# A change to a kernel

A Trainium2 kernel in Tile. Each change is traced through the code before it is run; then its result is given, and at the end why.

## The inputs

From the reference program:

~~~python
kernel_name = 'mk_gnn_preln_d1_gnn_r8_e49cb8'
_drawn_inputs = setup_inputs
def setup_inputs(seed: int=0):
    np.random.seed(seed)
    _w = jnp.asarray
    def _rec_inputs():
        import jax
        import jax.numpy as jnp
        _gk = jax.random.key(seed)
        x = -0.0003713 + 1 * jax.random.normal(jax.random.fold_in(_gk, 1), (6250, 256), jnp.float32)
        src = jax.random.randint(jax.random.fold_in(_gk, 2), (100000,), 0, 6250, jnp.int32)
        dst = jax.random.randint(jax.random.fold_in(_gk, 3), (100000,), 0, 6250, jnp.int32)
        _o = jnp.argsort(dst, stable=True)
        src = src[_o]
        dst = dst[_o]
        return (x, src, dst)
    x, src, dst = _rec_inputs()
    def _L0_gnn_setup():
        import jax, jax.numpy as jnp
        import numpy as np
        N = 6250
        E = 100000
        C = 256
        NOUT = 64
        NL = 4
        def _glorot(key, shape):
            fan_in, fan_out = (shape[-2], shape[-1])
            lim = np.sqrt(6.0 / (fan_in + fan_out)).astype(np.float32)
            return jax.random.uniform(key, shape, jnp.float32, -lim, lim)
        key = jax.random.key(seed)
        ks = jax.random.split(key, 16)
        inp = {'x': jax.random.normal(ks[0], (N, C), jnp.float32), 'src': jax.random.randint(ks[1], (E,), 0, N, jnp.int32), 'dst': jax.random.randint(ks[2], (E,), 0, N, jnp.int32), 'W1s': _glorot(ks[3], (NL - 1, C, C)), 'b1s': jax.random.normal(ks[4], (NL - 1, C), jnp.float32) * 0.01, 'W2s': _glorot(ks[5], (NL - 1, C, C)), 'b2s': jax.random.normal(ks[6], (NL - 1, C), jnp.float32) * 0.01, 'W3s': _glorot(ks[7], (NL - 1, C, C)), 'b3s': jax.random.normal(ks[8], (NL - 1, C), jnp.float32) * 0.01, 'cW1': _glorot(ks[9], (C, C)), 'cb1': jax.random.normal(ks[10], (C,), jnp.float32) * 0.01, 'cW2': _glorot(ks[11], (C, NOUT)), 'cb2': jax.random.normal(ks[12], (NOUT,), jnp.float32) * 0.01, 'cW3': _glorot(ks[13], (NOUT, C)), 'cb3': jax.random.normal(ks[14], (C,), jnp.float32) * 0.01}
        return inp
    _L0_gnn_all = _L0_gnn_setup()
    _L0_gnn_in = {k: v for k, v in _L0_gnn_all.items() if k in ('W1s', 'b1s', 'W2s', 'b2s', 'W3s', 'b3s', 'cW1', 'cb1', 'cW2', 'cb2', 'cW3', 'cb3')}
    del _L0_gnn_all
    return {'x': x, 'src': src, 'dst': dst, 'L0_gnn_W1s': _L0_gnn_in['W1s'], 'L0_gnn_b1s': _L0_gnn_in['b1s'], 'L0_gnn_W2s': _L0_gnn_in['W2s'], 'L0_gnn_b2s': _L0_gnn_in['b2s'], 'L0_gnn_W3s': _L0_gnn_in['W3s'], 'L0_gnn_b3s': _L0_gnn_in['b3s'], 'L0_gnn_cW1': _L0_gnn_in['cW1'], 'L0_gnn_cb1': _L0_gnn_in['cb1'], 'L0_gnn_cW2': _L0_gnn_in['cW2'], 'L0_gnn_cb2': _L0_gnn_in['cb2'], 'L0_gnn_cW3': _L0_gnn_in['cW3'], 'L0_gnn_cb3': _L0_gnn_in['cb3']}
def setup_inputs(seed=0):
    import zlib
    import numpy as np
    out = dict(_drawn_inputs(seed))
    spreads = {}
    factors = {'x': 36.531,
     'L0_gnn_b1s': 64.0,
     'L0_gnn_b2s': 39.015,
     'L0_gnn_b3s': 29.823,
     'L0_gnn_cb1': 200.0,
     'L0_gnn_cb2': 200.0,
     'L0_gnn_cb3': 200.0}
    for name, (base, spread) in spreads.items():
        noise = np.random.default_rng([zlib.crc32(name.encode()), seed]).standard_normal(out[name].shape)
        drawn = base * np.exp(spread * noise) if base else spread * noise
        out[name] = jnp.asarray(drawn.astype(out[name].dtype))
    for name, factor in factors.items():
        out[name] = (out[name] * factor).astype(out[name].dtype)
    return out
~~~

## The kernel

This version passes the check below. Parts that the changes do not touch are left out, as marked.

~~~python
from contextlib import ExitStack
import concourse.bass as bass
import concourse.tile as tile
from concourse import mybir
from concourse.masks import make_identity
from concourse._compat import with_exitstack
F32 = mybir.dt.float32
I32 = mybir.dt.int32
U8 = mybir.dt.uint8
F32R = mybir.dt.float32r
BF16 = mybir.dt.bfloat16
AF = mybir.ActivationFunctionType
OP = mybir.AluOpType
PSUM = bass.MemoryType.PSUM
DRAM = bass.MemoryType.DRAM
P = 128
# ... lines 17 to 36 left out
):
    nc = tc.nc
    N, C = x.shape
    (E,) = src.shape
    NLAYER = W1s.shape[0]
    NOUT = cW2.shape[1]
    EPS = 1e-5
    KC = C // P
    NT = -(-N // P)
    LAST = N - (NT - 1) * P
    EC = -(-E // P)
    NB = NT + 1
# ... lines 49 to 55 left out
    dram = ctx.enter_context(tc.tile_pool(name="dram", bufs=1, space=DRAM))
# ... lines 57 to 73 left out
    def rows_io(ap, t0, n, sb, load):
        whole = n if t0 + n < NT or LAST == P else n - 1
        if whole:
            d = ap[t0 * P:(t0 + whole) * P, :].rearrange("(t p) c -> p t c", p=P)
            s = sb[:, :whole, :]
            nc.sync.dma_start(out=s if load else d, in_=d if load else s)
        if whole < n:
            d = ap[(t0 + whole) * P:N, :]
            s = sb[:LAST, whole, :]
            nc.sync.dma_start(out=s if load else d, in_=d if load else s)
# ... lines 84 to 91 left out
        for t0, n in groups:
# ... lines 93 to 107 left out
    with tc.tile_pool(name="prep", bufs=1) as prep, tc.tile_pool(
        name="norm", bufs=2
    ) as norm, tc.tile_pool(
        name="prep_ps", bufs=2, space=PSUM
    ) as pps, tc.tile_pool(name="prep_ps1", bufs=1, space=PSUM) as pps1:
# ... lines 113 to 142 left out
        ones_row = prep.tile([P, EC], F32, name="ones_row")
        nc.vector.memset(ones_row, 1.0)
        before_i = prep.tile([P, P], I32, name="before_i")
        nc.gpsimd.iota(before_i, pattern=[[1, P]], base=0, channel_multiplier=-1)
        before = prep.tile([P, P], F32, name="before")
        nc.vector.tensor_scalar(before, before_i, 0.0, None, op0=OP.is_gt)
        iota_t = prep.tile([P, NSLOT], F32, name="iota_t")
        nc.gpsimd.iota(iota_t, pattern=[[1, NSLOT]], base=0, channel_multiplier=0,
                       allow_small_or_imprecise_dtypes=True)
        eq = prep.tile([P, NB, EC], U8, name="eq")
        cnt = prep.tile([P, NB], F32, name="cnt")
        for b in range(NB):
            nc.vector.tensor_scalar(eq[:, b, :], hi, float(b), None, op0=OP.is_equal,
# ... lines 156 to 158 left out
        tiles_i = prep.tile([P, NB], I32, name="tiles_i")
        nc.vector.tensor_scalar(tiles_i, tot, float(P - 1), None, op0=OP.add)
        nc.vector.tensor_scalar(tiles_i, tiles_i, 7, None, op0=OP.arith_shift_right)
        tiles = prep.tile([P, NB], F32, name="tiles")
        nc.vector.tensor_copy(tiles, tiles_i)
        ends = prep.tile([P, NB], F32, name="ends")
        nc.vector.tensor_tensor_scan(ends, ones_row[:, :NB], tiles, 0.0, op0=OP.mult, op1=OP.add)
        base = prep.tile([P, NB], F32, name="base")
        nc.vector.tensor_sub(base, ends, tiles)
        nc.vector.tensor_scalar(base, base, float(P), -1.0, op0=OP.mult, op1=OP.add)
        prior = pps1.tile([P, NB], F32, name="prior")
        nc.tensor.matmul(prior, before, cnt, start=True, stop=True)
# ... lines 171 to 173 left out
        tt_i = prep.tile([P, 1], I32, name="tt_i")
        nc.vector.tensor_scalar(tt_i[:NB], tot_t[:NB], float(P - 1), None, op0=OP.add)
        nc.vector.tensor_scalar(tt_i[:NB], tt_i[:NB], 7, None, op0=OP.arith_shift_right)
        tt = prep.tile([P, 1], F32, name="tt")
        nc.vector.tensor_copy(tt[:NB], tt_i[:NB])
        start_t = pps1.tile([P, 1], F32, name="tot_t")
        nc.tensor.matmul(start_t[:NB], before[:NB, :NB], tt[:NB], start=True, stop=True)
        first = prep.tile([P, 1], F32, name="first")
        nc.vector.tensor_copy(first[:NB], start_t[:NB])
        begun = prep.tile([P, NSLOT], F32, name="begun")
        nc.vector.tensor_scalar(begun[:NT], iota_t[:NT], first[:NT, 0:1], None, op0=OP.is_ge)
        for s in range(0, NSLOT, 512):
# ... lines 186 to 188 left out
            nc.vector.tensor_scalar(off[:, s:s + w], row[:, :w], -1.0, float(C),
                                    op0=OP.add, op1=OP.mult)
        rank = prep.tile([P, EC], F32, name="rank")
        nc.vector.memset(rank, 0.0)
        for b in range(NB):
            run = pps.tile([P, EC], F32, name="run")
            nc.vector.tensor_tensor_scan(run, ones_row, eq[:, b, :], base[:, b:b + 1],
                                         op0=OP.mult, op1=OP.add)
            nc.vector.copy_predicated(rank, eq[:, b, :], run)
        slot = prep.tile([P, EC], I32, name="slot")
        nc.vector.tensor_copy(slot, rank)
        lane = prep.tile([P, EC], I32, name="lane")
        nc.vector.tensor_scalar(lane, slot, P - 1, None, op0=OP.bitwise_and)
        nc.vector.tensor_scalar(slot, slot, 7, None, op0=OP.arith_shift_right)
        addr = prep.tile([P, EC], I32, name="addr")
        nc.vector.scalar_tensor_tensor(addr, lane, float(NSLOT), slot, op0=OP.mult, op1=OP.add)
        scatters = []
        for c in range(EC):
# ... lines 207 to 212 left out
            tc.declare_no_dep(st.ins, group="scatter", reason="each edge has a slot of its own")
            tc.add_to_no_dep_group("scatter", st.ins)
            scatters.append(st.ins)
        norm_relu(norm)
        held = prep.tile([P, NSLOT], I32, name="held")
        ld = nc.sync.dma_start(out=held, in_=slots.rearrange("(p t) one -> p (t one)", p=P))
        for st in scatters:
            tc.add_manual_dep(
                ld.ins, st.name,
                mybir.DependencyInfo(mybir.DependencyClass.Sync, mybir.DependencyReason.DATA),
                reason="the scatters don't wait for each other",
            )
        nc.vector.tensor_scalar(idx, held, 7, None, op0=OP.arith_shift_right)
        held_lo = prep.tile([P, NSLOT], I32, name="held_lo")
# ... lines 227 to 247 left out
    for l in range(NLAYER):
        layers.append((
# ... lines 250 to 257 left out
    work = ctx.enter_context(tc.tile_pool(name="work", bufs=2))
    gath = ctx.enter_context(tc.tile_pool(name="gath", bufs=24))
    hots = ctx.enter_context(tc.tile_pool(name="hots", bufs=AHEAD + 4))
    ps_e = ctx.enter_context(tc.tile_pool(name="ps_e", bufs=3, space=PSUM))
    ps_m = ctx.enter_context(tc.tile_pool(name="ps_m", bufs=5, space=PSUM))
    def aggregate(table):
        rows, hot, at = {}, {}, {}
        def ready(j):
            rows[j] = gath.tile([P, C], F32, name="rows")
            nc.gpsimd.indirect_dma_start(
                out=rows[j], out_offset=None, in_=table[:, :],
# ... lines 269 to 272 left out
        with tc.manual_schedule(engines={mybir.EngineType.DVE}):
            for j in range(AHEAD):
                ready(j)
            for j in range(NTILE):
# ... lines 277 to 284 left out
                nc.tensor.matmul(sums, hot.pop(j), rows.pop(j), start=True, stop=True)
# ... lines 286 to 298 left out
    def mlp(weights, mid, table):
        w1, b1, w2, b2, w3, b3 = weights
        for t0, n in groups:
# ... lines 302 to 311 left out
            if table is None:
# ... lines 313 to 316 left out
            for i in range(0, n, 2):
                m = min(2, n - i)
                ps = ps_m.tile([P, 2, C], F32, name="ps")
                for q in range(m):
                    cols = slice((i + q) * P, (i + q + 1) * P)
                    if table is None:
# ... lines 323 to 327 left out
                if table is None:
# ... lines 329 to 332 left out
            if table is None:
                rows_io(out, t0, n, o, False)
            else:
                rows_io(table, t0, n, acc3[:, t0:t0 + n, :], False)
# ... lines 337 to 362 left out
):
    nc = tc.nc
    N, C = x.shape
    (E,) = src.shape
    NLAYER = W1s.shape[0]
    NOUT = cW2.shape[1]
    EPS = 1e-5
    KC = C // P
    NT = -(-N // P)
    LAST = N - (NT - 1) * P
    GD = 4
    NSUB = 2 * NT
    GSUB = 64 // GD
    HW = NT * GD
    STEP = 64
    assert NT <= STEP and STEP * GD <= 256
    W = 512
    AHEAD = 3
    BATCH = 4
    Q = P // 4
    T = 16
# ... lines 384 to 387 left out
    CH = 7
    assert NT % CH == 0
    EB = -(-E // P)
    NEAR = 10 * P
    EC = 892
    FULL = 112
    REST = E - FULL * EC
    assert NSUB < P and 96 <= FULL < P and FULL % 16 == 0 and 0 < REST <= EC - P
# ... lines 396 to 406 left out
    assert sorted(made) == sorted(place_of) and sum(gone[-3]) == panels[0][0] and gone[-2] == panels[-1] and all(n == gone[0][1] for _, n in gone[:-1]) and sorted(
# ... lines 408 to 414 left out
    assert sorted(b for o in over for b in o) == sorted(own) and max(map(len, over)) == 4
# ... lines 416 to 418 left out
    dram = ctx.enter_context(tc.tile_pool(name="dram", bufs=1, space=DRAM))
# ... lines 420 to 426 left out
    idx = const.tile([P, left[NQ]], I32, name="idx")
    late_at = const.tile([P, NO], I32, name="late_at")
    late_ends = const.tile([P, NO, 2], I32, name="late")
# ... lines 430 to 440 left out
    ends_d = dram.tile([1, 2 * (E + P)], I32, name="ends_d")
    w31d = [dram.tile([P, (KC + 1) * C], F32, name=f"w31_{l}") for l in range(NLAYER)]
    mats = [dram.tile([P, NT // CH, n, CH * P], U8, name=f"mat{p}") for p, (_, n) in enumerate(stock)]
    def rows_io(ap, t0, n, sb, load, queue=nc.sync):
        done = []
        whole = n if t0 + n < NT or LAST == P else n - 1
        if whole:
            d = ap[t0 * P:(t0 + whole) * P, :].rearrange("(t p) c -> p t c", p=P)
            s = sb[:, :whole, :]
            done.append(queue.dma_start(out=s if load else d, in_=d if load else s))
        if whole < n:
            for r0, r1 in ((0, LAST // 16 * 16), (LAST // 16 * 16, LAST)):
                d = ap[(t0 + whole) * P + r0:(t0 + whole) * P + r1, :]
                s = sb[r0:r1, whole, :]
                done.append(queue.dma_start(out=s if load else d, in_=d if load else s))
        return done
# ... lines 457 to 461 left out
    def load_biases(pool):
        R = 3 * NLAYER + 2
        rows = pool.tile([R, C], F32, name="brows", bufs=1)
        nc.gpsimd.memset(rows, 0.0)
        r = 0
        for ap in (b1s, cb1, b2s, b3s, cb2):
            n, c = ap.shape if len(ap.shape) == 2 else (1, ap.shape[0])
            nc.sync.dma_start(out=rows[r:r + n, :c], in_=ap if len(ap.shape) == 2
                                else ap.rearrange("(o c) -> o c", o=1))
            if c < P:
                nc.sync.dma_start(out=rows[r:r + n, c:2 * c], in_=ap.rearrange("(o c) -> o c", o=1))
            r += n
        bias = const.tile([P, KC, R], F32, name="bias")
        def turn():
            ps = ps_m.tile([P, W], F32, name="ps")
            for k in range(KC):
                nc.tensor.transpose(ps[:, k * R:(k + 1) * R], rows[:, k * P:(k + 1) * P],
                                    ident[:R, :R])
            return lambda: nc.scalar.copy(bias, ps[:, :KC * R].rearrange("p (k r) -> p k r", k=KC))
        n = NLAYER + 1
        return turn, ([bias[:, :, l] for l in range(n)],
                      [bias[:, :, n + l] for l in range(NLAYER)] + [bias[:, :, R - 1]],
                      [bias[:, :, n + NLAYER + l] for l in range(NLAYER)])
    def fused(pool, w3_aps, w1_aps, turn, b3):
# ... lines 486 to 490 left out
        yield
        def turn_w3(k, box):
# ... lines 493 to 495 left out
            return lambda: nc.scalar.copy(box["w3t"][:, k, :], ps[:, :C])
        def times(i, l, box):
# ... lines 498 to 503 left out
            return lambda: nc.scalar.copy(box["w"][:, i, :], ps[:, :C])
# ... lines 505 to 510 left out
        for l in range(NLAYER):
            box = dict(w3=w3, w1=w1)
            box["w3t"] = pool.tile([P, KC, C], F32, name="w3t", bufs=1)
            yield
            shut()
            open_copies.extend(turn_w3(k, box) for k in range(KC))
            yield
            shut()
            w3 = left_of(l + 1)
            box["w"] = pool.tile([P, KC + 1, C], F32, name="w31", bufs=1)
            open_copies.extend(times(i, l, box) for i in range(KC))
            yield
            shut()
            open_copies.append(times(KC, l, box))
            w1 = right_of(l + 1)
# ... lines 526 to 532 stand in the diff
            tc.add_manual_dep(
                ins.ins, what[0],
                mybir.DependencyInfo(mybir.DependencyClass.Sync,
                                     mybir.DependencyReason.DATA),
                reason=reason,
            )
    def ask(n):
        for _ in range(min(n, len(asks))):
            to, e, at = asks.pop(0)
# ... lines 542 to 545 left out
            after(got, "edges are asked for a few at a time")
    def look(pool):
# ... lines 548 to 551 left out
        assert FR < FP and (EB - FR * FC) % (FP - FR) == 0 and (EB - FR * FC) // (FP - FR) <= FC
        firsts_i = pool.tile([P, FC], I32, name="firsts_i", bufs=1)
        nc.vector.memset(firsts_i, FAR)
        with nc.allow_non_contiguous_dma(reason="each tile's first destination"):
# ... lines 556 to 559 left out
        lows = pool.tile([P, NSUB], F32, name="near", bufs=1)
        nc.gpsimd.iota(lows, pattern=[[64, NSUB]], base=0, channel_multiplier=0,
                       allow_small_or_imprecise_dtypes=True)
        R = FULL + 1
# ... lines 564 to 566 left out
        run = pool.tile([P, EC + 1], I32, name="run", bufs=1)
        srcs = pool.tile([P, EC], I32, name="srcs", bufs=1)
        nc.vector.memset(run[96:], FAR)
        nc.gpsimd.memset(srcs[96:], 0)
        for e, to, m in ((dst, run, EC + 1), (src, srcs, EC)):
            nc.scalar.dma_start(out=to[:FULL, :m], in_=bass.AP(tensor=e.tensor, offset=e.offset,
                                                              ap=[[EC, FULL], [1, m]]))
            nc.scalar.dma_start(out=to[FULL:R, :REST],
                                in_=e[FULL * EC:E].rearrange("(o e) -> o e", o=1))
        yield
        low = pool.tile([P, 1], F32, name="low", bufs=1)
        nc.gpsimd.iota(low, pattern=[[0, 1]], base=0, channel_multiplier=64,
# ... lines 579 to 598 left out
        for c in range(FC):
            nc.tensor.matmul(ps[:NSUB, 0:1], under[:FP, c, :], ones[:FP, 0:1], start=(c == 0),
                             stop=(c == FC - 1))
        def store(to, of, rest):
            of = of.rearrange("p e t -> p (e t)")
            cut = 2 * FULL * EC
            nc.scalar.dma_start(out=to[0:1, :cut].rearrange("o (p x) -> (o p) x", p=FULL),
                                in_=of[:FULL])
# ... lines 607 to 619 stand in the diff
        nc.vector.tensor_scalar(at[:NSUB], at[:NSUB], 0.0, float(E - NEAR), op0=OP.max, op1=OP.min)
        at_i = pool.tile([P, 1], I32, name="at_i", bufs=1)
        nc.vector.tensor_copy(at_i[:NSUB], at[:NSUB])
        near_i = pool.tile([P, NEAR], I32, name="near_i", bufs=1)
        nc.gpsimd.indirect_dma_start(
# ... lines 625 to 630 stand in the diff
        yield
        names = pool.tile([P, NO, 4], F32, name="names", bufs=1)
        nc.gpsimd.memset(names, float(NSUB))
        for k, o in enumerate(over):
            nc.gpsimd.iota(names[:, k, :len(o)], pattern=[[1, len(o)]], base=o[0],
                           channel_multiplier=0, allow_small_or_imprecise_dtypes=True)
        lane = pool.tile([P, 1], F32, name="lane", bufs=1)
        nc.gpsimd.iota(lane, pattern=[[0, 1]], base=0, channel_multiplier=1,
                       allow_small_or_imprecise_dtypes=True)
        place_i = pool.tile([P, NQ, PW], I32, name="hi", bufs=1)
        for q, (b, _) in enumerate(gone):
            nc.gpsimd.iota(place_i[:, q, :], pattern=[[1, PW]], base=T * b, channel_multiplier=0)
        halves = pool.tile([P, 3], I32, name="halves", bufs=1)
        nc.gpsimd.iota(halves[:, 0:1], pattern=[[0, 1]], base=0, channel_multiplier=1)
        nc.vector.tensor_scalar(halves[:, 1:2], halves[:, 0:1], 1, None, op0=OP.arith_shift_right)
# ... lines 646 to 649 left out
        nc.vector.tensor_copy(block, halves[:, 1:2])
        nc.vector.tensor_scalar(since, halves[:, 1:2], float(T), None, op0=OP.mult)
        nc.vector.tensor_scalar(even, halves[:, 2:3], -1.0, 1.0, op0=OP.mult, op1=OP.add)
        for q, (b, _) in enumerate(gone):
            nc.gpsimd.iota(place[:, q:q + 1], pattern=[[0, 1]], base=T * P * b,
                           channel_multiplier=P, allow_small_or_imprecise_dtypes=True)
        node = pool.tile([P, GSUB, NSUB - S0], F32, name="chunk", bufs=1)
        nc.gpsimd.iota(node, pattern=[[STEP * GD, GSUB], [STEP * 64, NSUB - S0]],
# ... lines 658 to 667 stand in the diff
        starts = pool.tile([NSUB, GSUB], I32, name="starts", bufs=1)
        under = junk.rearrange("p (q e) -> p q e", q=GSUB + 1)
        shape = [NSUB, GSUB + 1, NEAR // FINE]
        nc.vector.tensor_tensor(under[:NSUB], near[:NSUB, None, ::FINE].to_broadcast(shape),
                                steps[:NSUB, :, None].to_broadcast(shape), OP.is_lt)
        rough = pool.tile([P, GSUB + 1], F32, name="rough", bufs=1)
        nc.vector.tensor_reduce(rough[:NSUB], under[:NSUB], axis=mybir.AxisListType.X, op=OP.add)
        nc.vector.tensor_scalar(rough[:NSUB], rough[:NSUB], float(FINE), float(-FINE), op0=OP.mult,
# ... lines 676 to 678 left out
        nc.vector.tensor_scalar(starts, rough[:NSUB, :GSUB], float(E - P), 2.0, op0=OP.min,
                                op1=OP.mult)
        parts_of = [(0, 6), (6, 6), (12, 4)]
        assert sum(n for _, n in parts_of) == GSUB
        taken = {}
        def windows(i):
            q0, n = parts_of[i]
            w = taken[i] = pool.tile([P, n, P, 2], F32, name="split", bufs=2)
            for q in range(n):
                asks.append((w[:NSUB, q].rearrange("p e t -> p (e t)"), split_d,
# ... lines 689 to 691 left out
        yield
        for i in range(len(EXACT)):
            nc.scalar.activation(junk2[:NSUB], near[:NSUB], AF.Sign, bias=edge[:NSUB, i:i + 1],
                                 accum_out=less[:NSUB, i:i + 1])
            if i != 1:
                yield
        nc.vector.tensor_scalar(less[:NSUB], less[:NSUB], -0.5, float(NEAR // 2), op0=OP.mult,
                                op1=OP.add)
        nc.vector.tensor_scalar(first[:NSUB], less[:NSUB], at[:NSUB, 0:1], None, op0=OP.add)
        NV = 3 + len(CUTS)
        both = pool.tile([P, NV], F32, name="both", bufs=1)
        sel = pool.tile([P, NQ, PW], F32, name="srcs", bufs=1)
        some = pool.tile([P, NQ, PW], F32, name="junk", bufs=1)
        nc.vector.tensor_scalar(both[:NSUB, 0:1], first[:NSUB, 0:1], even[:NSUB, 0:1], None,
                                op0=OP.mult)
        nc.vector.tensor_scalar(both[:NSUB, 1:2], low[:NSUB], even[:NSUB, 0:1], None, op0=OP.mult)
        nc.vector.tensor_scalar(both[:NSUB, 4:6], less[:NSUB, 1:3], less[:NSUB, 0:1], None,
                                op0=OP.subtract)
        nc.vector.tensor_scalar(both[:NSUB, 2:4], both[:NSUB, 4:6], even[:NSUB, 0:1], None,
                                op0=OP.mult)
        nc.vector.tensor_tensor(more[:NSUB], both[:NSUB, 5:6], both[:NSUB, 4:5], OP.subtract)
        nc.vector.scalar_tensor_tensor(both[:NSUB, 4:5], more[:NSUB], even[:NSUB, 0:1],
                                       both[:NSUB, 4:5], op0=OP.mult, op1=OP.add)
        nc.vector.tensor_scalar(some[:NSUB], place_i[:NSUB], since[:NSUB, 0:1], float(T - 1),
                                op0=OP.subtract, op1=OP.is_le)
        nc.vector.tensor_scalar(sel[:NSUB], place_i[:NSUB], since[:NSUB, 0:1], 0.0,
                                op0=OP.subtract, op1=OP.is_ge)
        nc.vector.tensor_tensor(sel[:NSUB], sel[:NSUB], some[:NSUB], OP.mult)
        begin_size = pool.tile([P, 2, NO, 4], F32, name="begins", bufs=1)
        for i, c in enumerate((0, 5)):
            nc.vector.tensor_scalar(begin_size[:NSUB, i], names[:NSUB], block[:NSUB, 0:1],
                                    both[:NSUB, c:c + 1], op0=OP.is_equal, op1=OP.mult)
        yield
# ... lines 725 to 738 left out
        short = float((T - own[NT - 1]) * P)
        nc.vector.tensor_scalar(begins[:, k, i:i + 1], begins[:, k, i:i + 1], short, None,
                                op0=OP.subtract)
        nc.vector.tensor_scalar(rest[:, k, i:i + 1], rest[:, k, i:i + 1], short, None, op0=OP.add)
        nc.vector.tensor_scalar(rest, rest, float(-T * P), 0.0, op0=OP.add, op1=OP.max)
# ... lines 744 to 748 left out
        nc.vector.tensor_scalar(rest, rest, float(P), None, op0=OP.is_gt)
        nc.vector.tensor_reduce(wrong[:, 5:6], rest, axis=mybir.AxisListType.XY, op=OP.max)
        part = pool.tile([P, NQ], F32, name="part", bufs=1)
        nc.vector.scalar_tensor_tensor(part[:PW], spread[:PW, :, 1], float(-T), spread[:PW, :, 0],
                                       op0=OP.mult, op1=OP.add)
        nc.vector.tensor_tensor(part[:PW], part[:PW], place[:PW], OP.add)
        from_i = pool.tile([P, NQ], I32, name="from_i", bufs=1)
        nc.vector.tensor_scalar(from_i[:PW], part[:PW], float(E), 2.0, op0=OP.min, op1=OP.mult)
        base = pool.tile([P, NQ], F32, name="base", bufs=1)
        nc.vector.tensor_scalar(base[:PW], spread[:PW, :, 1], -1.0, None, op0=OP.add)
        gds = pool.tile([P, NQ, P, 2], I32, name="near_i", bufs=1)
        for q, (_, n) in enumerate(gone):
            asks.append((gds[:n * T, q].rearrange("p e t -> p (e t)"), ends_d,
                         from_i[:n * T, q:q + 1]))
        yield
        def divided(i):
# ... lines 765 to 770 stand in the diff
                    for k in range(m):
                        nc.tensor.transpose(ps[:, k * NSUB:(k + 1) * NSUB],
                                            w[:NSUB, k0 + k, :, j], ident[:NSUB, :NSUB])
                    v = ps[:, :m * NSUB].rearrange("p (q s) -> p q s", q=m)[:, :, S0:]
                    cut = slice(q0 + k0, q0 + k0 + m)
                    if j:
                        nc.scalar.copy(o[:, cut, :], v)
# ... lines 778 to 791 stand in the diff
        nc.vector.tensor_reduce(wrong[:R, 0:1], down[:R], axis=mybir.AxisListType.X, op=OP.max)
        yield
        size = pool.tile([P, GSUB], F32, name="size", bufs=1)
        nc.vector.tensor_tensor(size[:NSUB], rough[:NSUB, 1:], rough[:NSUB, :GSUB], OP.subtract)
        nc.vector.tensor_scalar(size[:NSUB], size[:NSUB], float(P - FINE), None, op0=OP.is_gt)
        nc.vector.tensor_reduce(wrong[:NSUB, 1:2], size[:NSUB], axis=mybir.AxisListType.X,
                                op=OP.max)
        nc.vector.tensor_scalar(wrong[:NSUB, 2:3], less[:NSUB, 2:], float(NEAR), None,
                                op0=OP.is_ge)
        nc.vector.scalar_tensor_tensor(wrong[:NSUB, 2:3], first[:NSUB, 2:], float(E),
                                       wrong[:NSUB, 2:3], op0=OP.is_lt, op1=OP.mult)
        nc.vector.scalar_tensor_tensor(begins, begins, float(T * P), since4, op0=OP.add,
                                       op1=OP.subtract)
        nc.vector.tensor_tensor(rest[:, :, 1:], begins[:, :, 1:], begins[:, :, :3], OP.subtract)
        nc.vector.tensor_copy(rest[:, :, 0], begins[:, :, 0])
        nc.vector.scalar_tensor_tensor(rest, since4, lane[:, 0:1], rest, op0=OP.is_le, op1=OP.mult)
        nc.vector.tensor_reduce(begins[:, :, 0], rest, axis=mybir.AxisListType.X, op=OP.add)
        nc.vector.tensor_scalar(begins[:, :, 0], begins[:, :, 0], lane[:, 0:1], float(E - 1),
                                op0=OP.add, op1=OP.min)
        nc.vector.tensor_scalar(late_at, begins[:, :, 0], 2.0, None, op0=OP.mult)
        off = spread[:, :, 2:2 + len(CUTS)]
        for i, (c0, c1) in enumerate(CUTS):
            nc.vector.tensor_scalar(off[:PW, :, i], off[:PW, :, i],
                                    float((c0 + c1) * P // 2), 2.0 / ((c1 - c0) * P),
                                    op0=OP.subtract, op1=OP.mult)
        nc.vector.tensor_tensor(off[:PW], off[:PW], off[:PW], OP.mult)
        nc.vector.tensor_scalar(off[:PW], off[:PW], 1.0004, None, op0=OP.is_gt)
        for w, (q0, q1) in ((3, (0, NQ - 1)), (4, (NQ - 1, NQ))):
            rows = gone[q0][1] * T
            nc.vector.tensor_reduce(wrong[:rows, w:w + 1], off[:rows, q0:q1, :],
                                    axis=mybir.AxisListType.XY, op=OP.max)
        yield
        ask(len(asks))
        yield
        fd = pool.tile([P, NQ, P], F32, name="run", bufs=1)
        fs = pool.tile([P, NQ, P], F32, name="near", bufs=1)
        for q0, q1 in ((0, NQ - 1), (NQ - 1, NQ)):
            r = gone[q0][1] * T
            nc.vector.tensor_tensor(fd[:r, q0:q1], gds[:r, q0:q1, :, 0],
                                    base[:r, q0:q1, None].to_broadcast([r, q1 - q0, P]),
                                    OP.subtract)
            nc.scalar.copy(fs[:r, q0:q1], gds[:r, q0:q1, :, 1])
        yield
        for t, o in ((fs, idx), (fd, rel)):
# ... lines 836 to 839 left out
            if o is idx:
# ... lines 841 to 848 left out
        pending.append(places)
        yield
# ... lines 851 to 855 left out
        nc.vector.tensor_reduce(amiss, bad[:1, :6], axis=mybir.AxisListType.X, op=OP.add)
        nc.vector.tensor_scalar(good, amiss, 0.0, None, op0=OP.is_equal)
    def normed(pool, ps_t, ps_z):
        G, LEAD = 6, 4
        w1 = load_w("w1_0", W1s[0], pool, nc.scalar, bufs=1)
        each = {}
        rstd = pool.tile([P, NT], F32, name="rstd", bufs=1)
        shift = pool.tile([P, NT], F32, name="shift", bufs=1)
# ... lines 864 to 886 stand in the diff
                both = pool.tile([P, G, 2], F32, name="pair", bufs=2)
                nc.vector.tensor_tensor(apart[:, :m], v[:, :m, 1], v[:, :m, 4], OP.subtract)
                nc.vector.tensor_tensor(both[:, :m, :], v[:, :m, 1:3], v[:, :m, 4:6], OP.add)
                nc.vector.scalar_tensor_tensor(apart[:, :m], apart[:, :m], float(C // 4),
                                               apart[:, :m], op0=OP.mult, op1=OP.mult)
                nc.vector.tensor_tensor(both[:, :m, 1], both[:, :m, 1], apart[:, :m], OP.add)
                std = pool.tile([P, G], F32, name="std", bufs=2)
                nc.scalar.activation(std[:, :m], both[:, :m, 1], AF.Sqrt, bias=eps, scale=1.0 / C)
                stds.append((s, t0, m, std, both))
        def settle(s):
            while stds and stds[0][0] <= s:
                _, t0, m, std, both = stds.pop(0)
                nc.vector.reciprocal(rstd[:, t0:t0 + m], std[:, :m])
                nc.vector.scalar_tensor_tensor(shift[:, t0:t0 + m], both[:, :m, 0], -0.5,
                                               rstd[:, t0:t0 + m], op0=OP.mult, op1=OP.mult)
        def scale(s):
            i0, n = pairs[s]
            h[s] = pool.tile([P, 2, C], F32, name="h", bufs=2)
            for i in range(i0, i0 + n):
                nc.scalar.activation(h[s][:, i - i0, :], xs[i // G * G][:, i % G, :], AF.Relu,
                                     bias=shift[:, i:i + 1], scale=rstd[:, i:i + 1])
        def turn(s):
            n = pairs[s][1]
            hs = h.pop(s)
            pt = ps_t.tile([P, W], F32, name="agg")
# ... lines 912 to 916 left out
            nc.scalar.copy(ht[s][:, :, :n * P],
                           pt.rearrange("p (c n) -> p c n", c=KC)[:, :, :n * P])
        def times(s):
            n = pairs[s][1]
            t = ht.pop(s)
            zp[s] = ps_z.tile([P, W], F32, name="bp")
# ... lines 923 to 926 left out
            paced[:] = [mm.ins.name]
        def out(s):
            i0, n = pairs[s]
# ... lines 930 to 932 left out
            copy = nc.scalar.copy if s % 3 == 1 else nc.vector.tensor_copy
            copy(o, zp.pop(s)[:, :n * C].rearrange("p (i c) -> p i c", c=C))
        def four(s):
            if s % 2 == 0 and s + 1 < len(pairs):
                return None
            i0 = pairs[s - s % 2][0]
            return i0, pairs[s][0] + pairs[s][1] - i0, s - s % 2
        def high(s):
            if four(s):
                i0, n, k = four(s)
                nc.scalar.copy(XY[:, i0:i0 + n, :C], zs[k][:, :n, :])
        def low(s):
            if four(s):
                i0, n, k = four(s)
                nc.vector.tensor_tensor(XY[:, i0:i0 + n, C:], zs[k][:, :n, :],
                                        XY[:, i0:i0 + n, :C].bitcast(F32), OP.subtract)
        def keep(s):
# ... lines 950 to 983 stand in the diff
            turn_biases, (b1, b2, b3) = load_biases(prep)
# ... lines 985 to 999 stand in the diff
                next(rows)
                ask(2)
                if i in STAGES:
                    next(looked, None)
            for _ in rows:
                pass
            for _ in ahead_w:
                pass
            for _ in looked:
                pass
            still = ps_t.tile([P, W], F32, name="agg")
            for _ in range(8):
                nc.tensor.matmul(still, XY[:, 1, :P], XY[:, 0, :], start=True, stop=True)
        work = ctx.enter_context(tc.tile_pool(name="work", bufs=1))
# ... lines 1014 to 1032 left out
        pairs = {}
        def pair(hots, k):
            if k < len(batches):
                s = batches[k][0]
                pairs[s] = hots.tile([P, 2, GSUB, 2], BF16, name="pairs", bufs=3)
                nc.scalar.copy(pairs[s], clT[:, :, :, s - S0, None].to_broadcast([P, 2, GSUB, 2]))
# ... lines 1039 to 1044 left out
        def low_hot(hots, k):
            if k < len(batches):
                s, q0 = batches[k]
                lo = hots.tile([P, BATCH, P], BF16, name="lo", bufs=2)
                one_hot(lo, lanes, pairs[s][:, 1, q0:q0 + BATCH, :], P)
                hot[k] = [lo]
        def high_hot(hots, k):
            if k < len(batches):
                s, q0 = batches[k]
                hi = hots.tile([P, BATCH, HW], BF16, name="hi", bufs=2)
                one_hot(hi, cols, pairs[s][:, 0, q0:q0 + BATCH, :], HW)
                hot[k].append(hi)
        def build(hots, ats, ps_b):
            each = GSUB // BATCH
# ... lines 1059 to 1063 left out
            for k, (s, q0) in enumerate(batches):
# ... lines 1065 to 1068 left out
                if q0 == 0:
                    pair(hots, k + each)
                for q in range(0, BATCH, 2):
# ... lines 1072 to 1080 left out
                    if step % 2 or step <= 2 * PRE:
                        nc.scalar.copy(o, v)
# ... lines 1083 to 1093 left out
                    yield
        CHUNKS = [0, 1, 3, 4, 5, 6, 2]
        assert 4 // panels[0][1] == 1 and sorted(CHUNKS) == [*range(NT // CH)]
# ... lines 1097 to 1110 left out
        def later(n, fn):
            due.append((now[0] + n, fn))
        def job(first, last, fn):
            jobs.append((now[0] + first, now[0] + last, fn))
        queue, lock = [], [0]
        def step(visit):
            g = queue[0]
            rush = any(o["hurry"] for o in queue)
            first, last = g["first"], g["last"]
            if rush:
                first = min(first, g["since"] + 3)
            if now[0] < max(first, free[0]) or not (visit or last <= now[0] or rush):
# ... lines 1123 to 1127 left out
            if g["steps"]:
                g["first"], g["last"] = now[0] + g["far"], now[0] + g["far"] + (0 if g["brisk"] else SPAN)
            else:
                queue.pop(0)
        def tick(layer):
            now[0] += 1
            run = [f for t, f in due if t <= now[0]]
            due[:] = [(t, f) for t, f in due if t > now[0]]
            for f in run:
                f()
            visit = layer.meets()
            for task in list(jobs):
                first, last, fn = task
                if max(first, lock[0]) <= now[0] and (visit or last <= now[0]):
# ... lines 1142 to 1150 left out
        def split(l, j, m, z):
            fresh.update((l + 1, k) for k in range(j, j + m))
            nc.scalar.copy(XY[:, j:j + m, :C], z[:, :m, :])
            later(1, lambda: nc.vector.tensor_tensor(XY[:, j:j + m, C:], z[:, :m, :],
                                                     XY[:, j:j + m, :C].bitcast(F32), OP.subtract))
        def reload(l, j):
            if (l, j) in used and (l, j) in kept and l < NLAYER:
                wanted.append((l, j))
                bring()
        def bring():
            while wanted:
# ... lines 1162 to 1164 left out
                elif late is not None and l == 0 and lent[1] < BACK:
# ... lines 1166 to 1172 left out
                rows_io(tables[l + 1], j, 1, z, True)
                def back(l=l, j=j, z=z, of=of):
                    split(l, j, 1, z)
# ... lines 1176 to 1181 left out
        def bring_inputs(b0, n):
            assert layers[NLAYER].sent == len(layers[NLAYER].order)
            assert layers[NLAYER].done == layers[NLAYER].n
            inputs[b0] = [gath.tile([P, C], F32, name="rows") for _ in range(n)]
            for i, t in enumerate(inputs[b0]):
                rows_io(x, b0 + i, 1, t[:, None, :], True)
# ... lines 1188 to 1191 left out
        def mlp(l, b0, n, h1, hurry, far, brisk=False):
# ... lines 1193 to 1202 left out
            def second(i):
                if i == 0:
                    h2.append(work.tile([P, KC, W], F32, name="h2"))
# ... lines 1206 to 1236 left out
            def ask_inputs():
                for i in range(0, n, 2):
# ... lines 1239 to 1242 left out
                    rows_io(x, b0 + i, m, xt, True)
            def given_out(i, m, ps):
                w3 = weights[l][1]
                if b0 in inputs:
                    xs = inputs[b0][i:i + m]
                else:
                    xt = asked_for[i]
                    xs = [xt[:, :m, :]]
# ... lines 1251 to 1254 left out
                def add():
                    each = m // len(xs)
                    for q, t in enumerate(xs):
                        o = slice(q * each, (q + 1) * each)
                        t = t if each == m else t[:, None, :]
                        nc.vector.tensor_tensor(z[:, o, :], v[:, o, :], t, OP.add)
                later(soon, add)
                later(soon + 1, lambda: rows_io(out, b0 + i, m, z, False,
                                                nc.scalar if b0 in inputs and i else nc.sync))
            def third(i):
# ... lines 1265 to 1284 left out
                def store():
                    rows_io(tables[l + 1], b0 + i, m, z, False)
                    blocks = range(b0 + i, b0 + i + m)
                    kept.update((l, j) for j in blocks)
                    if all((l, j) in used for j in blocks):
                        split(l, b0 + i, m, z)
                    else:
                        for j in blocks:
                            reload(l, j)
                    if sum(1 for k, _ in kept if k == l) == NT:
                        layers[l + 1].begin()
                        later(1, lambda: load_weights(l + 1))
                later(2 * soon - 1, store)
# ... lines 1298 to 1313 left out
            queue.append(dict(steps=[seconds, thirds], since=now[0], first=now[0] + wait,
                              last=now[0] + wait + (0 if hurry or brisk else SPAN),
                              far=2 if hurry else far, hurry=hurry, brisk=brisk))
        class Gathered:
            def __init__(self, l):
                self.l, self.sent, self.done = l, 0, 0
                self.first, self.rest, self.turns = None, 0, []
# ... lines 1321 to 1329 left out
                self.rows, self.us, self.hots = {}, [], -1
                self.order, self.upto, self.shared = [], [0], {}
                seen_over = set()
                for g, rounds in self.visits:
# ... lines 1334 to 1338 left out
                    assert len(used_at) == own[b] + len(new)
                    self.order += [(g, k) for k in sorted(used_at, key=lambda k: (used_at[k], k))]
                    self.upto.append(len(self.order))
            def meets(self):
                if self.first is None or self.done == self.n or now[0] < self.rest:
                    return False
                return now[0] >= ends[self.l] + LATE[self.l] or clock[0] >= self.first + (
                    self.upto[self.done + 1] - self.upto[1]) * self.pace
            def begin(self):
                if self.l:
                    self.one_hots(0)
                else:
                    later(PRE // 2, pending.pop())
# ... lines 1352 to 1355 left out
                self.first = clock[0] + self.lead
            def flow(self):
                if self.first is not None:
                    self.send(int((clock[0] - self.first + self.lead) / self.pace) + 1)
            def send(self, upto):
                while self.sent < min(upto, len(self.order)):
# ... lines 1362 to 1367 left out
                    else:
# ... lines 1369 to 1371 left out
                        t = gath.tile([P, C], F32, name="rows")
                        self.rows[g, k] = t
# ... lines 1374 to 1379 left out
                    after(got, "rows are asked for evenly over a layer")
# ... lines 1381 to 1521 left out
        ends = [sum(1 for k, *_ in units if k <= l) for l in range(NLAYER + 1)]
# ... lines 1523 to 1537 left out
        def passed(t, ins=None):
# ... lines 1539 to 1543 left out
        def prepare(u):
            while ready[0] < min(u, len(units)):
# ... lines 1546 to 1562 left out
                each = CH * (4 // n)
# ... lines 1564 to 1610 left out
        def product_of_team(b0, n, ps_a, beside, hurry):
            us, h1 = [], []
            def turn(i, two):
# ... lines 1614 to 1616 left out
                if not h1:
                    if not hurry:
                        held.add(b0)
                    h1.append(work.tile([P, KC, W], F32, name="h1", bufs=2) if hurry else
# ... lines 1621 to 1690 left out
        with tc.tile_pool(name="hots", bufs=1) as hots, tc.tile_pool(
            name="ats", bufs=1
        ) as ats, tc.tile_pool(name="rings", bufs=AHEAD + 2) as rings, tc.tile_pool(
            name="gath", bufs=22
        ) as gath, tc.tile_pool(
            name="ps_a", bufs=2, space=PSUM
        ) as ps_a, tc.tile_pool(name="ps_b", bufs=3, space=PSUM) as ps_b:
# ... lines 1698 to 1718 left out
        gath = ctx.enter_context(tc.tile_pool(name="gath2", bufs=27))
# ... lines 1720 to 1746 left out
):
# ... lines 1748 to 1752 left out
    done = nc.values_load(good[0:1, 0:1], min_val=0, max_val=1)
# ... lines 1754 to 1759 left out
def kernel(**inputs):
# ... lines 1761 to 1765 left out
    for name in _INS:
        a = _np.ascontiguousarray(inputs[name])
        arrays[f"in_{name}_dram"] = a
        args.append(nc.dram_tensor(f"in_{name}_dram", a.shape, mybir.dt.from_np(a.dtype), kind="ExternalInput").ap())
    shape, dtype = _OUT
    args.append(nc.dram_tensor("out_0_dram", shape, mybir.dt.from_np(_np.dtype(dtype)), kind="ExternalOutput").ap())
# ... lines 1772 to 1775 left out
~~~

## The check

Each version is built for the chip and then run in the instruction-level simulator with its race detector on. The run must end, and the outputs must be finite and agree with the reference within bounds. A version can fail by a data race, a semaphore race, a deadlock, NaN or inf, wrong values, a read of memory that it has not written, or a refusal by the build. The simulator fills memory that was never written with NaN and refuses most reads of bytes that still belong to an earlier tile. Tile gives a tile its slot at its first write; tiles of one tag take their slots in the order in which the code first writes them, while other ready work may be reordered; a deadlock over slots is found when the kernel is built.

## Change 1, to the kernel above

~~~diff
--- before.py
+++ after.py
@@ -526,7 +526,7 @@
             yield
             shut()
             nc.sync.dma_start(out=w31d[l], in_=box["w"].rearrange("p k c -> p (k c)"))
-    paced, asks, awaited, pending = [], [], [], []
+    paced, asks, pending = [], [], []
     def after(ins, reason, what=None):
         what = paced if what is None else what
         if what:
@@ -607,13 +607,6 @@
             nc.scalar.dma_start(out=to[0:1, cut:cut + 2 * rest], in_=of[FULL:R, :2 * rest])
         chunk = pool.tile([P, EC], I32, name="chunk", bufs=1)
         split = pool.tile([P, EC, 2], F32, name="split", bufs=2)
-        ends = pool.tile([P, EC, 2], I32, name="split", bufs=2)
-        nc.scalar.copy(ends[:R, :, 0], run[:R, :EC])
-        nc.scalar.copy(ends[:R, :, 1], srcs[:R])
-        store(ends_d, ends, REST + P)
-        nc.vector.tensor_scalar(chunk[:R], srcs[:R], 7, None, op0=OP.arith_shift_right)
-        nc.vector.scalar_tensor_tensor(split[:R, :, 0], run[:R, :EC], float(STEP), chunk[:R],
-                                       op0=OP.mult, op1=OP.add)
         yield
         at = pool.tile([P, 1], F32, name="at_f", bufs=1)
         nc.vector.tensor_scalar(at[:NSUB], ps[:NSUB, 0:1], -1.0, float(P), op0=OP.add, op1=OP.mult)
@@ -625,6 +618,9 @@
             out=near_i[:NSUB, :], out_offset=None, in_=dst.rearrange("(o e) -> o e", o=1),
             in_offset=bass.IndirectOffsetOnAxis(ap=at_i[:NSUB, 0:1], axis=1),
         )
+        nc.vector.tensor_scalar(chunk[:R], srcs[:R], 7, None, op0=OP.arith_shift_right)
+        nc.vector.scalar_tensor_tensor(split[:R, :, 0], run[:R, :EC], float(STEP), chunk[:R],
+                                       op0=OP.mult, op1=OP.add)
         nc.vector.scalar_tensor_tensor(split[:R, :, 1], chunk[:R], float(-P), srcs[:R],
                                        op0=OP.mult, op1=OP.add)
         store(split_d, split, REST)
@@ -658,10 +654,14 @@
                        base=STEP * 64 * S0, channel_multiplier=0,
                        allow_small_or_imprecise_dtypes=True)
         yield
+        ends = pool.tile([P, EC, 2], I32, name="split", bufs=2)
+        nc.scalar.copy(ends[:R, :, 0], run[:R, :EC])
+        nc.scalar.copy(ends[:R, :, 1], srcs[:R])
+        store(ends_d, ends, REST + P)
+        yield
         near = pool.tile([P, NEAR], F32, name="near", bufs=1)
-        ins = nc.vector.tensor_scalar(near[:NSUB], near_i[:NSUB], low[:NSUB, 0:1], None,
-                                      op0=OP.subtract)
-        awaited.append(ins.ins.name)
+        nc.vector.tensor_scalar(near[:NSUB], near_i[:NSUB], low[:NSUB, 0:1], None,
+                                op0=OP.subtract)
         less = pool.tile([P, 3], F32, name="less", bufs=1)
         junk2 = near_i.bitcast(BF16)[:, :NEAR]
         first = pool.tile([P, 3], F32, name="first", bufs=1)
@@ -765,6 +765,8 @@
             q0, n = parts_of[i]
             w = taken.pop(i)
             for j, o in enumerate((cT, loT)):
+                if j:
+                    yield
                 for k0 in range(0, n, 3):
                     m = min(3, n - k0)
                     ps = ps_m.tile([P, W], F32, name="ps")
@@ -778,14 +780,14 @@
                     else:
                         nc.vector.tensor_tensor(o[:, cut, :], v, node[:, cut, :], OP.subtract)
         ask(len(asks) - NQ - parts_of[1][1])
-        divided(0)
+        yield from divided(0)
         windows(2)
         yield
         ask(len(asks) - NQ - parts_of[2][1])
-        divided(1)
+        yield from divided(1)
         yield
         ask(len(asks))
-        divided(2)
+        yield from divided(2)
         yield
         down = pool.tile([P, EC], BF16, name="junk", bufs=1)
         nc.vector.tensor_tensor(down[:R], run[:R, 1:EC + 1], run[:R, :EC], OP.is_lt)
@@ -864,23 +866,23 @@
         xs, h, ht, zp, zs, stds = {}, {}, {}, {}, {}, []
         assert nc.vector.BN_STATS_DIM == 6 and C % 4 == 0
         pairs = [(i, min(2, NT - i)) for i in range(0, NT, 2)]
-        def load(t0):
-            n = min(G, NT - t0)
-            xs[t0] = pool.tile([P, G, C], F32, name="xs", bufs=4)
+        def load(t0, i0=0, i1=G):
+            n = min(i1, NT - t0)
+            if i0 == 0:
+                xs[t0] = pool.tile([P, G, C], F32, name="xs", bufs=4)
             if t0 + n == NT and LAST < P:
                 nc.gpsimd.memset(xs[t0][:, n - 1, :], 0.0)
-            done = rows_io(x, t0, n, xs[t0], True)
-            if 2 * G <= t0 < 4 * G:
-                for ins in done:
-                    after(ins, "what the first edges need is on its way before", awaited)
+            rows_io(x, t0 + i0, n - i0, xs[t0][:, i0:, :], True)
+        HEAD = 2
+        group_of = {i: 0 if i < HEAD else max(i // G * G, HEAD) for i in range(NT)}
         def moments(s):
             i0, n = pairs[s]
-            t0 = i0 // G * G
+            t0 = group_of[i0]
             if i0 == t0:
                 each[t0] = pool.tile([P, G, 6], F32, name="stats", bufs=2)
             for i in range(i0, i0 + n):
-                nc.vector.bn_stats(each[t0][:, i - t0, :], xs[t0][:, i - t0, :])
-            if (i0 + n) % G == 0 or i0 + n == NT:
+                nc.vector.bn_stats(each[t0][:, i - t0, :], xs[i // G * G][:, i % G, :])
+            if group_of.get(i0 + n) != t0:
                 m = i0 + n - t0
                 v = each.pop(t0)
                 apart = pool.tile([P, G], F32, name="apart", bufs=1)
@@ -950,34 +952,43 @@
             if four(s):
                 i0, n, k = four(s)
                 rows_io(tables[0], i0, n, zs.pop(k), False)
-        for t0 in (0, G):
-            load(t0)
+        load(0, 0, HEAD)
+        yield
+        load(0, HEAD)
+        load(G)
         yield
         moments(0)
         yield
-        for s in range(1, LEAD):
-            moments(s)
-        settle(LEAD - 1)
-        yield
+        settle(0)
+        yield
+        first_moments = ((1, 2), (3, 4), (5, 6))
+        assert [k for ks in first_moments for k in ks] == [*range(1, len(first_moments) + LEAD)]
         for s in range(len(pairs) + 5):
             if s == 1:
                 for t0 in (2 * G, 3 * G):
                     load(t0)
+            if s < len(first_moments):
+                settle(s + LEAD)
             if s % (G // 2) == 0 and s and s * 2 + 3 * G < NT:
                 load(s * 2 + 3 * G)
             for lag, f in ((3, out), (4, high), (0, scale), (1, turn), (2, times), (-LEAD, moments),
                            (4, low), (5, keep)):
-                if 0 <= s - lag < len(pairs) and (f is not moments or s - lag >= LEAD):
+                if f is moments and s < len(first_moments):
+                    for k in first_moments[s]:
+                        f(k)
+                elif 0 <= s - lag < len(pairs):
                     f(s - lag)
-            settle(s + LEAD - 1)
+            if s >= len(first_moments):
+                settle(s + LEAD - 1)
             yield
     with tc.manual_schedule():
         with tc.tile_pool(name="prep", bufs=2) as prep, tc.tile_pool(
             name="ps_t", bufs=2, space=PSUM
         ) as ps_t, tc.tile_pool(name="ps_z", bufs=2, space=PSUM) as ps_z:
             looked = look(prep)
+            rows = normed(prep, ps_t, ps_z)
+            next(rows)
             next(looked)
-            rows = normed(prep, ps_t, ps_z)
             next(rows)
             make_identity(nc, ident)
             nc.vector.memset(eps, EPS)
@@ -985,15 +996,13 @@
             ahead_w = fused(prep, [W3s[l] for l in range(NLAYER)],
                             [W1s[l + 1] for l in range(NLAYER - 1)] + [cW1], turn_biases, b3)
             next(ahead_w)
+            next(rows)
             next(looked)
             next(rows)
-            next(looked)
             for t, pattern in ((cols, [[1, NT], [STEP, GD]]), (lanes, [[1, P]]), (colf, [[1, P]])):
                 nc.gpsimd.iota(t, pattern=pattern, base=0, channel_multiplier=0,
                                allow_small_or_imprecise_dtypes=True)
-            next(rows)
-            next(looked)
-            STAGES = (1, 2, 3, 4, 5, 9, 13, 15, 16, 17, 18, 20, 21)
+            STAGES = (0, 1, 3, 5, 6, 7, 8, 9, 13, 14, 15, 16, 18, 19, 20, 21, 22, 23, 24)
             for i in range(len(range(0, NT, 2)) + 5):
                 if i >= 1:
                     next(ahead_w, None)
~~~

### Trace

1. The diff, hunk by hunk.
 - `awaited` is removed.
 - In `look`, the `ends` tile (tag "split", bufs=2), its two scalar copies and `store(ends_d, ...)` leave the stage that allocates `chunk`.
 - The `chunk` shift and the `split[..., 0]` write move behind the indirect load of `near_i`.
 - The `ends` work returns after `node`, with a yield after it. `near` loses its `awaited` mark.
 - `divided` becomes a generator with a yield between its two transposed outputs, driven by `yield from`.
 - `load` takes `i0, i1`. `moments` uses `group_of`, so tag "stats" holds groups of 2, 4, 6, 6, ... blocks.
 - The head of `normed` loads 2 blocks first, and `first_moments` and new settle rules set the first trips.
 - The driver reorders the `next` calls and changes `STAGES`.

2. Tag "split". First writes now come in the order `split`, `ends`, window 0, window 1, window 2. Does any writer need a slot whose last reader is written later? `split` is last read by `store(split_d, ...)`, and `ends` by `store(ends_d, ...)`. Both stores precede every window, because window requests are appended after `near`. The third window is appended only after `yield from divided(0)` ends, when every transpose of window 0 has been issued. No cycle arises.

3. Names read by the moved copies. `ends` reads `run[:R, :EC]` and `srcs[:R]`. Tag "srcs" is next used by `sel` and tag "run" by `fd`, both written later, so both sources are still held. Tag "chunk" passes to `node`; the last read of `chunk` is the `split[..., 1]` write, which precedes the `node` iota. `ends_d` is read by the requests built from `gds`, after its store. This part is sound.

4. Yields inside `divided`. At each yield the driver may run `ask(2)`. Requests leave with `asks.pop(0)`, first in, first out. Before `divided(0)`, `ask(len(asks) - NQ - 6)` leaves at most window 1 and the NQ requests of `gds`, so window 0 has been asked for. During its yield, window 1 goes to the other slot, or `gds` goes to tag "near_i", whose old readers (the `junk2` activations) are already issued. `w`, `cut` and `o` are generator locals. Each `ps` is read out before the yield, so no PSUM bank is held across it by this code.

5. Loads. `load(0, 0, 2)`: n = 2, creates `xs[0]`, fills blocks 0 and 1. `load(0, 2)`: n = 6, `rows_io(x, 2, 4, xs[0][:, 2:, :])` fills blocks 2 to 5. `load(6)` fills 6 blocks. `load(48)`: n = min(6, 1) = 1, with its memset. `xs` has 4 slots: 0, 6, 12, 18. `load(24)` at s = 3 reuses the slot of group 0, whose last reader is `scale(2)` at s = 2. That holds.

6. The driver. `next(rows)` runs four times before the loop: head load, remaining loads, `moments(0)`, `settle(0)`. `eps` is set by memset before the third, so the Sqrt bias is defined. The loop has 25 + 5 = 30 trips and so has the s loop.

7. Groups, with NT = 49. `group_of` maps 0, 1 to 0; 2 to 5 map to 2; 6 to 11 map to 6; 48 maps to 48. `moments(0)` closes with m = 2, since `group_of.get(2)` is 2. `moments(2)` closes group 2 with m = 4. `moments(5)` closes group 6 with m = 6, since `group_of.get(12)` is 12; `moments(3)` and `moments(4)` do not close it. `moments(24)`: `get(49)` is None, so it closes with m = 1. Indices are right.

8. Do the statistics reach `rstd` and `shift` before `scale` reads them? Only `settle` writes those tiles.
 - Before the loop: `settle(0)` writes columns 0 and 1.
 - s = 0: `settle(4)` finds nothing. `scale(0)` reads columns 0 and 1. `moments(1)`, `moments(2)` queue (2, 2, 4).
 - s = 1: `settle(5)` writes columns 2 to 5. `scale(1)` reads 2 and 3. `moments(3)`, `moments(4)` queue nothing.
 - s = 2: `settle(6)` finds an empty list. `scale(2)` reads 4 and 5. `moments(5)` queues (5, 6, 6); `moments(6)` only starts group 12. The tail `if s >= len(first_moments)` is 2 >= 3, false, so nothing is settled.
 - s = 3: `if s < len(first_moments)` is false, so there is no settle at the head. The tuple runs `out(0)`, then `scale(3)`, which reads `bias=shift[:, i:i + 1], scale=rstd[:, i:i + 1]` for i = 6 and 7. The tail `settle(6)` that would write columns 6 to 11 comes after.

9. Could another line write columns 6 and 7 first? `rstd` and `shift` are `pool.tile([P, NT], ..., bufs=1)` under their own tags, and the printed lines contain no memset of them. The diff prints the setup of `normed` after line 864 contiguously; line 863 is `shift` itself and `rstd` is the line before, so no initialisation fits between. Could scheduling lift `settle(6)` above `scale(3)`? The dependency follows code order: the later reciprocal is a write after read and must wait for the activation. In the old code, trip 2 ended with `settle(5)` and covered these columns; the new tail condition removes that call.

10. Consequence. At s = 3 the Relu activation takes a `[P, 1]` scale and bias from bytes that have never been written, on every schedule. These bytes are NaN in the simulator, and the result would flow into `h`, the transposes and every later layer. From s = 4 on, `scale(4)` reads columns 8 and 9, written by the tail of trip 3, so only blocks 6 and 7 are hit.

11. Remaining place: the removed `awaited` marks could at most delay the `xs` loads of groups 12 and 18. They guarded no shared bytes, so their loss orders nothing that correctness needs.

12. Weighing. The slot changes, the generator yields and the new load ranges close. The single certain fault is the missing settle between `moments(5)` in trip 2 and `scale(3)` in trip 3. It is first met as a read of unwritten columns 6 and 7 of `rstd` and `shift`; NaN in the output would be its consequence. The forecast is a failure by a read of memory never written.

Verdict before the run: it reads memory that it has not written, or goes out of bounds (chance of passing: 4 in 100).

### Result

The version read memory that it had not written, or went out of bounds.

~~~text
RuntimeError: Attempt to read data for sbuf tensor shift_118 (id: 23) accessed memory that's uninitialized
~~~

## Trying a fix

Steps 8 to 10 found it. The message names `shift_118`, the `shift` that `scale(3)` reads at columns 6 and 7; its id 23 adds nothing. The repair must settle the entry `(5, 6, 6)` after `moments(5)` in trip 2, before `scale(3)` in trip 3.

~~~diff
--- before.py
+++ after.py
@@ -979,5 +979,5 @@
                 elif 0 <= s - lag < len(pairs):
                     f(s - lag)
-            if s >= len(first_moments):
+            if s >= len(first_moments) - 1:
                 settle(s + LEAD - 1)
             yield
~~~

Trip 2 now ends with `settle(5)`, which writes columns 6 to 11 of `rstd` and `shift` before `scale(3)`. Group 12 closes in trip 4 and is settled in trip 5, before `scale(6)`; later groups keep that distance. No tile, request or yield is added, so slots and stage counts stay. The remaining risk is a second fault in the moved `ends` work or the new stages, which the early stop could have hidden. Chance of passing: 88 in 100.

The patched version passed the check.

The run confirms that settling the group of blocks 6 to 11 in trip 2 lets the check pass; the patched version was not run on a chip. The patch cures the fault, since the columns are now written before they are read. It gives up the one-trip gap between closing that group and settling it. A settling call in trip 3 ahead of `scale(3)` would also do. No run tested the other hunks alone.

## Why change 1 failed

A column of `rstd` and `shift` must be written before the activation that takes it as scale or bias, and the code's own order of write and read decides this. The check refuses the uninitialized bytes. A chip would be harmed too (not run): ScalarE applies scale and bias per partition, and whatever SBUF held would scale blocks 6 and 7. Before the change, `settle(s + LEAD - 1)` ended trip 2 as `settle(5)`.

The trace in hindsight. The forecast before the first run was right, and by the real cause. Step 8 decided it, with step 7 giving that group 6 closes at `moments(5)` with m = 6; step 9's old `settle(5)` in trip 2 also holds. Step 2 places the window requests although the lines after `windows` are left out, and the orders for windows 0 and 1 in steps 2 and 4 rest on them. The result settles the doubt in step 9 about another writer of `shift`. The patched version keeps the slot reuse and the generator yields of steps 2 to 4 and passes, which supports closing them. One detail of step 4 is false: the activations that name `junk2` do not read `near_i`. They read `near` and write `junk2`, which lies on the bytes of `near_i`; the reader of `near_i` is the `tensor_scalar` that makes `near`. Both stand in the code before the requests of `gds`, so the conclusion of step 4 is not changed.

To carry over. When a software-pipelined loop gets special first trips, list for each trip which columns the settling call has written before the consumer reads them, above all at the trip where the head call stops and the tail call begins.
